# A change to a kernel

A Trainium2 kernel in Tile for eight cores. Each change is traced through the code before it is run; then its result is given, and at the end why.

## The inputs

From the reference program:

~~~python
kernel_name = 'mk_seq_preln_d1_jaxref_r8_823598'
_drawn_inputs = setup_float32
def setup_float32(seed: int=0):
    np.random.seed(seed)
    _w = jnp.asarray
    def _L0_attn_setup():
        import jax, jax.numpy as jnp
        import numpy as np
        B, S, D = (2, 256, 128)
        N_HEADS, N_KV_HEADS = (16, 4)
        HEAD_DIM = D // N_HEADS
        KV_GROUPS = N_HEADS // N_KV_HEADS
        ROPE_BASE = 10000.0
        def _apply_rope(t, cos, sin):
            t1, t2 = jnp.split(t, 2, axis=-1)
            return jnp.concatenate([t1 * cos - t2 * sin, t1 * sin + t2 * cos], axis=-1)
        key = jax.random.key(0)
        ks = jax.random.split(key, 5)
        s = 0.02
        return {'x': jax.random.normal(ks[0], (B, S, D), dtype=jnp.float32), 'wq': jax.random.normal(ks[1], (D, D), dtype=jnp.float32) * s, 'wk': jax.random.normal(ks[2], (D, N_KV_HEADS * HEAD_DIM), dtype=jnp.float32) * s, 'wv': jax.random.normal(ks[3], (D, N_KV_HEADS * HEAD_DIM), dtype=jnp.float32) * s, 'wo': jax.random.normal(ks[4], (D, D), dtype=jnp.float32) * s}
    _L0_attn_in = _L0_attn_setup()
    def _L0_ffn_setup():
        import jax, jax.numpy as jnp
        import numpy as np
        B, S, H, E, K, I = (1, 64, 128, 16, 4, 128)
        ALPHA, LIMIT = (1.702, 7.0)
        key = jax.random.key(0)
        ks = jax.random.split(key, 7)
        return {'hidden_states': jax.random.normal(ks[0], (B, S, H), jnp.float32), 'router_w': jax.random.normal(ks[1], (H, E), jnp.float32) * 0.02, 'router_b': jax.random.normal(ks[2], (E,), jnp.float32) * 0.02, 'gate_up_proj': jax.random.normal(ks[3], (E, H, 2 * I), jnp.float32) * 0.02, 'gate_up_bias': jax.random.normal(ks[4], (E, 2 * I), jnp.float32) * 0.02, 'down_proj': jax.random.normal(ks[5], (E, I, H), jnp.float32) * 0.02, 'down_bias': jax.random.normal(ks[6], (E, H), jnp.float32) * 0.02}
    _L0_ffn_in = _L0_ffn_setup()
    _d = {'L0_attn_x': _L0_attn_in['x'], 'L0_attn_wq': _L0_attn_in['wq'], 'L0_attn_wk': _L0_attn_in['wk'], 'L0_attn_wv': _L0_attn_in['wv'], 'L0_attn_wo': _L0_attn_in['wo'], 'L0_ffn_router_w': _L0_ffn_in['router_w'], 'L0_ffn_router_b': _L0_ffn_in['router_b'], 'L0_ffn_gate_up_proj': _L0_ffn_in['gate_up_proj'], 'L0_ffn_gate_up_bias': _L0_ffn_in['gate_up_bias'], 'L0_ffn_down_proj': _L0_ffn_in['down_proj'], 'L0_ffn_down_bias': _L0_ffn_in['down_bias']}
    _x0 = _d['L0_attn_x']
    _d['L0_attn_x'] = jax.random.normal(jax.random.fold_in(jax.random.key(0), 1), (8, 512, 128), dtype=_x0.dtype)
    del _x0
    return _d
def setup_float32(seed=0):
    import zlib
    import numpy as np
    out = dict(_drawn_inputs(seed))
    spreads = {}
    factors = {'L0_attn_wq': 8.0,
     'L0_attn_wk': 8.0,
     'L0_attn_wv': 8.0,
     'L0_attn_wo': 8.0,
     'L0_ffn_router_w': 3.801,
     'L0_ffn_router_b': 8.0,
     'L0_ffn_gate_up_proj': 4.154,
     'L0_ffn_gate_up_bias': 8.0,
     'L0_ffn_down_proj': 4.079,
     'L0_ffn_down_bias': 5.573}
    for name, (base, spread) in spreads.items():
        noise = np.random.default_rng([zlib.crc32(name.encode()), seed]).standard_normal(out[name].shape)
        drawn = base * np.exp(spread * noise) if base else spread * noise
        out[name] = jnp.asarray(drawn.astype(out[name].dtype))
    for name, factor in factors.items():
        out[name] = (out[name] * factor).astype(out[name].dtype)
    return out
def setup_inputs():
    return {k: jnp.asarray(v).astype(jnp.bfloat16) for k, v in setup_float32(0).items()}
~~~

## The kernel

This version passes the check below. Lines that stand in the diff are not repeated here, as marked.

~~~python
# ... lines 1 to 13 stand in the diff
def input_shard_spec():
    return {"L0_attn_x": (("core_a", "core_b", "hbm"), None, None)}
def _rope_table():
# ... lines 17 to 169 stand in the diff
            nc.vector.tensor_tensor(an[:], O[:, :, 0:8], rc[:].unsqueeze(2).to_broadcast([128, 16, 8]), op=A.mult)
# ... lines 171 to 178 stand in the diff
            mv = rot.tile([128, 2], F32, name="mv")
            rs = rot.tile([128, 1], F32, name="rs")
            nc.vector.bn_stats(st[:], x1[:, qb])
            nc.vector.bn_aggr(mv[:], st[:])
            nc.gpsimd.tensor_scalar(out=rs[:], in0=mv[:, 1:2], scalar1=1e-5, scalar2=None, op0=A.add)
            nc.gpsimd.tensor_tensor(rs[:], rs[:], nhalf[:, 0:1], op=A.pow)
# ... lines 185 to 199 stand in the diff
            lg = rot.tile([128, n, 16], F32, name="lg")
            k1 = rot.tile([128, n, 16], I32, name="k1")
            key = rot.tile([128, n, 16], F32, name="key")
            nc.vector.tensor_copy(lg[:].rearrange("p n e -> p (n e)"), L)
            bits = lg[:].bitcast(I32)
            nc.vector.tensor_scalar(out=k1[:], in0=bits, scalar1=31, scalar2=15, op0=A.arith_shift_right,
                                    op1=A.bitwise_and)
# ... lines 207 to 213 stand in the diff
            z = rot.tile([128, n, 16], F32, name="z")
# ... lines 215 to 334 stand in the diff
~~~

## The check

Each version is built for the chip and then run in the instruction-level simulator with its race detector on. The run must end, and the outputs must be finite and agree with the reference within bounds. A version can fail by a data race, a semaphore race, a deadlock, NaN or inf, wrong values, a read of memory that it has not written, or a refusal by the build. The simulator fills memory that was never written with NaN and refuses most reads of bytes that still belong to an earlier tile. Tile gives a tile its slot at its first write; tiles of one tag take their slots in the order in which the code first writes them, while other ready work may be reordered; a deadlock over slots is found when the kernel is built.

## Change 1, to the kernel above

~~~diff
--- before.py
+++ after.py
@@ -1,13 +1,13 @@
 from concourse import mybir, bass
 from concourse.dve_ops import TENSOR_ADD_SAT
 import numpy as np
-import ml_dtypes
 A = mybir.AluOpType
 F = mybir.ActivationFunctionType
 BF = mybir.dt.bfloat16
 F32 = mybir.dt.float32
 I32 = mybir.dt.int32
 AX = mybir.AxisListType
+E = mybir.EngineType
 SCALE = float(1.0 / np.sqrt(np.float32(8.0)))
 ALPHA = 1.702
 SILU_MAX = float(7.0 * ALPHA / (1.0 + np.exp(-7.0 * ALPHA)))
@@ -17,153 +17,174 @@
     inv = 1.0 / 10000.0 ** (np.arange(4, dtype=np.float32) / np.float32(4))
     ang = np.arange(512, dtype=np.float32)[:, None] * inv[None, :]
     c, s = np.cos(ang), np.sin(ang)
-    t = np.concatenate([c, c, s, s], axis=1).astype(np.float32)
+    t = np.concatenate([c, c, -s, s], axis=1).astype(np.float32)
     return np.ascontiguousarray(t.reshape(4, 128, 16).transpose(1, 0, 2)).reshape(128, 64)
 def kernel(tc, ins, outs):
     nc = tc.nc
     x, out = ins["L0_attn_x"], outs[0]
-    rope_d = nc.inline_tensor(_rope_table(), name="rope_tab")
-    tie_d = nc.inline_tensor(np.tile(15 - np.arange(16, dtype=np.int32), (128, 4)), name="tie_tab")
+    tab = np.concatenate([_rope_table().view(np.int32), np.tile(15 - np.arange(16, dtype=np.int32), (128, 2))], axis=1)
+    tab_d = nc.inline_tensor(np.ascontiguousarray(tab), name="const_tab")
     with tc.sbuf_pool(name="sb", bufs=1) as sb, tc.sbuf_pool(name="rot", bufs=4) as rot, \
-            tc.psum_pool(name="ps", bufs=1) as ps:
+            tc.sbuf_pool(name="ptp", bufs=6) as ptp, tc.psum_pool(name="ps", bufs=1) as ps, \
+            tc.manual_schedule(engines={E.Activation}):
         x_sb = sb.tile([128, 4, 128], BF, name="x_sb")
         win = sb.tile([128, 192], BF, name="win")
-        wall = sb.tile([128, 352], BF, name="wall")
+        wall = sb.tile([128, 272], BF, name="wall")
         wo_sb = sb.tile([128, 128], BF, name="wo_sb")
         gu_sb = sb.tile([128, 16, 256], BF, name="gu_sb")
         wd_sb = sb.tile([128, 16, 128], BF, name="wd_sb")
-        gub = sb.tile([16, 256], BF, name="gub")
-        db = sb.tile([16, 128], BF, name="db")
+        gubp = sb.tile([128, 256], BF, name="gubp")
+        dbp = sb.tile([128, 128], BF, name="dbp")
         rw = sb.tile([128, 16], BF, name="rw")
         rb = sb.tile([1, 16], BF, name="rb")
-        cs = sb.tile([128, 4, 16], F32, name="cs")
-        tie = sb.tile([128, 4, 16], I32, name="tie")
+        ctab = sb.tile([128, 96], I32, name="ctab")
         ident = sb.tile([128, 128], BF, name="ident")
         cmat = sb.tile([128, 128], BF, name="cmat")
-        sel = sb.tile([16, 16, 128], BF, name="sel")
+        ind = sb.tile([128, 4, 128], BF, name="ind")
         ones = sb.tile([1, 128], BF, name="ones")
-        bg = sb.tile([128, 16], F32, name="bg")
         bu = sb.tile([128, 16], F32, name="bu")
         nhalf = sb.tile([128, 4], F32, name="nhalf")
+        warm = sb.tile([1, 1], F32, name="warm")
         xT = sb.tile([128, 512], BF, name="xT")
-        qk = sb.tile([128, 4, 5, 4, 32], BF, name="qk")
-        vaug = sb.tile([128, 4, 4, 9], BF, name="vaug")
-        qT = sb.tile([128, 5, 512], BF, name="qT")
+        qk = [sb.tile([128, 5, 4, 32], BF, name=f"qk{j}") for j in range(4)]
+        vaug = [sb.tile([128, 4, 9], BF, name=f"vaug{j}") for j in range(4)]
+        qT = [sb.tile([128, 5, 128], BF, name=f"qT{j}") for j in range(4)]
         st1 = sb.tile([128, 4, 6], F32, name="st1")
         mv1 = sb.tile([128, 4, 2], F32, name="mv1")
-        ve1 = sb.tile([128, 4], F32, name="ve1")
         rs1 = sb.tile([128, 4], F32, name="rs1")
         csr = sb.tile([128, 4, 16], F32, name="csr")
         x1 = sb.tile([128, 4, 128], F32, name="x1")
-        xn2T = sb.tile([128, 512], BF, name="xn2T")
-        wT = sb.tile([16, 512], BF, name="wT")
-        a_sb = sb.tile([128, 2, 8, 512], BF, name="a_sb")
-        o_sb = sb.tile([128, 4, 128], BF, name="o_sb")
-        ev = [sb.tile([128, 8, 256], BF, name=f"ev{i}") for i in range(2)]
+        xn2T = [sb.tile([128, 128], BF, name=f"xn2T{j}") for j in range(4)]
+        wpad = sb.tile([128, 4, 4, 32], BF, name="wpad")
+        wT = [sb.tile([128, 128], BF, name=f"wT{j}") for j in range(4)]
+        a_sb = sb.tile([128, 4, 4, 512], BF, name="a_sb")
+        s_sb = sb.tile([128, 4, 4, 512], BF, name="s_sb")
+        act = sb.tile([128, 4, 16, 128], BF, name="act")
+        o01 = sb.tile([128, 2, 128], BF, name="o01")
+        o2 = sb.tile([128, 128], BF, name="o2")
+        o3 = sb.tile([128, 128], BF, name="o3")
+        ev01 = sb.tile([128, 8, 256], BF, name="ev01")
+        ev2 = sb.tile([128, 8, 128], BF, name="ev2")
+        ev3 = sb.tile([128, 8, 128], BF, name="ev3")
         SC = [ps.tile([128, 2, 512], F32, name=f"SC{i}") for i in range(2)]
-        PV = [ps.tile([128, 512], F32, name=f"PV{i}") for i in range(2)]
+        PVB = ps.tile([128, 512], F32, name="PVB")
         M0 = ps.tile([128, 512], F32, name="M0")
-        M1 = ps.tile([128, 512], F32, name="M1")
+        U = [ps.tile([128, 512], F32, name=f"U{i}") for i in range(2)]
+        cs = ctab[:, 0:64].bitcast(F32).rearrange("p (a b) -> p a b", a=4)
+        tie = ctab[:, 64:96].rearrange("p (a b) -> p a b", a=2)
         nc.sync.dma_start(out=x_sb[:], in_=x[0].rearrange("(j p) d -> p j d", p=128))
         nc.scalar.dma_start(out=win[:, 0:128], in_=ins["L0_attn_wq"][:, :])
         nc.scalar.dma_start(out=win[:, 128:160], in_=ins["L0_attn_wk"][:, :])
-        nc.scalar.dma_start(out=win[:, 160:192], in_=ins["L0_attn_wv"][:, :])
-        nc.sync.dma_start(out=cs[:].rearrange("p a b -> p (a b)"), in_=rope_d[:, :])
+        nc.sync.dma_start(out=win[:, 160:192], in_=ins["L0_attn_wv"][:, :])
+        nc.sync.dma_start(out=ctab[:], in_=tab_d[:, :])
+        nc.scalar.activation(out=warm[:], in_=nhalf[0:1, 0:1], func=F.Exp)
         nc.sync.dma_start(out=wo_sb[:], in_=ins["L0_attn_wo"][:, :])
         nc.sync.dma_start(out=rw[:], in_=ins["L0_ffn_router_w"][:, :])
         nc.sync.dma_start(out=rb[:], in_=ins["L0_ffn_router_b"][:].unsqueeze(0))
-        nc.sync.dma_start(out=gub[:], in_=ins["L0_ffn_gate_up_bias"][:, :])
-        nc.sync.dma_start(out=db[:], in_=ins["L0_ffn_down_bias"][:, :])
-        nc.sync.dma_start(out=tie[:].rearrange("p a b -> p (a b)"), in_=tie_d[:, :])
+        for r in range(4):
+            nc.sync.dma_start(out=gubp[32 * r:32 * r + 4, :], in_=ins["L0_ffn_gate_up_bias"][4 * r:4 * r + 4, :])
         for i in range(2):
             nc.sync.dma_start(out=gu_sb[:, 8 * i:8 * i + 8, :],
                               in_=ins["L0_ffn_gate_up_proj"][8 * i:8 * i + 8].rearrange("e h f -> h e f"))
+        for r in range(4):
+            nc.sync.dma_start(out=dbp[32 * r:32 * r + 4, :], in_=ins["L0_ffn_down_bias"][4 * r:4 * r + 4, :])
         nc.sync.dma_start(out=wd_sb[:], in_=ins["L0_ffn_down_proj"].rearrange("e h f -> h e f"))
+        nc.vector.memset(nhalf[:], -0.5)
+        nc.vector.memset(cmat[:], -1.0 / 128)
         nc.gpsimd.memset(ident[:], 0.0)
         nc.gpsimd.affine_select(out=ident[:], in_=ident[:], pattern=[[1, 128]], base=0, channel_multiplier=-1,
                                 compare_op=A.not_equal, fill=1.0)
-        nc.vector.memset(cmat[:], -1.0 / 128)
         nc.gpsimd.affine_select(out=cmat[:], in_=cmat[:], pattern=[[1, 128]], base=0, channel_multiplier=-1,
                                 compare_op=A.not_equal, fill=127.0 / 128)
-        nc.vector.memset(nhalf[:], -0.5)
-        nc.vector.memset(qk[:], 0.0)
-        nc.vector.memset(qk[:, :, 4, :, 8:9], 1.0)
-        nc.vector.memset(vaug[:, :, :, 8:9], 1.0)
+        for j in range(4):
+            nc.vector.memset(qk[j][:], 0.0)
+            nc.vector.memset(qk[j][:, 4, :, 8:9], 1.0)
+            nc.vector.memset(vaug[j][:, :, 8:9], 1.0)
+        nc.vector.memset(gubp[:], 0.0)
+        nc.vector.memset(dbp[:], 0.0)
         nc.vector.memset(ones[:], 1.0)
-        nc.vector.memset(sel[:], 0.0)
         for j in range(4):
             nc.vector.bn_stats(st1[:, j], x_sb[:, j])
             nc.vector.bn_aggr(mv1[:, j], st1[:, j])
-        nc.vector.tensor_scalar(out=ve1[:], in0=mv1[:, :, 1], scalar1=1e-5, scalar2=None, op0=A.add)
-        nc.gpsimd.tensor_tensor(rs1[:], ve1[:], nhalf[:], op=A.pow)
-        nc.gpsimd.affine_select(out=sel[:], in_=sel[:], pattern=[[1, 16], [0, 128]], base=0, channel_multiplier=-1,
-                                compare_op=A.not_equal, fill=1.0)
+            if j == 0 or j == 3:
+                lo = 0 if j == 0 else 1
+                nc.gpsimd.tensor_scalar(out=rs1[:, lo:j + 1], in0=mv1[:, lo:j + 1, 1], scalar1=1e-5, scalar2=None,
+                                        op0=A.add)
+                nc.gpsimd.tensor_tensor(rs1[:, lo:j + 1], rs1[:, lo:j + 1], nhalf[:, lo:j + 1], op=A.pow)
+        xTp = U[0][:].bitcast(BF)
+        xTq = U[1][:].bitcast(BF)
+        nc.tensor.transpose(xTp[:, 0:128], x_sb[:, 0], ident[:])
         nc.tensor.matmul(M0[:, 0:192], lhsT=cmat[:], rhs=win[:], start=True, stop=True)
-        xTp = M1[:].bitcast(BF)
-        for j in range(4):
-            nc.tensor.transpose(xTp[:, 128 * j:128 * j + 128], x_sb[:, j], ident[:])
-        nc.scalar.activation(out=wall[:, 0:192], in_=M0[:, 0:192], func=F.Copy)
-        nc.scalar.activation(out=xT[:], in_=xTp[:, 0:512], func=F.Copy)
+        for j in range(1, 4):
+            nc.tensor.transpose(xTq[:, 128 * j:128 * j + 128], x_sb[:, j], ident[:])
         m0h = M0[:, 0:160].rearrange("p (h d) -> p h d", d=8)
-        wrh = wall[:, 192:352].rearrange("p (h d) -> p h d", d=8)
-        nc.vector.tensor_scalar(out=wrh[:, :, 0:4], in0=m0h[:, :, 4:8], scalar1=-1.0, scalar2=None, op0=A.mult)
-        nc.vector.tensor_copy(wrh[:, :, 4:8], m0h[:, :, 0:4])
-        nc.vector.tensor_tensor(csr[:], cs[:], rs1[:].unsqueeze(2).to_broadcast([128, 4, 16]), op=A.mult)
-        for j in range(4):
+        wrh = wall[:, 0:240].rearrange("p (h d) -> p h d", d=12)
+        nc.scalar.activation(out=xT[:, 0:128], in_=xTp[:, 0:128], func=F.Copy)
+        nc.scalar.activation(out=wrh[:, :, 4:12], in_=m0h, func=F.Copy)
+        nc.vector.tensor_copy(wrh[:, :, 0:4], m0h[:, :, 4:8])
+        nc.vector.tensor_copy(wall[:, 240:272], M0[:, 160:192])
+        nc.scalar.activation(out=xT[:, 128:512], in_=xTq[:, 128:512], func=F.Copy)
+        nc.vector.tensor_tensor(csr[:, 0], cs[:, 0], rs1[:, 0:1].to_broadcast([128, 16]), op=A.mult)
+        def qkv(j, T, evac):
             P = SC[j // 2][:, j % 2]
-            nc.tensor.matmul(P[:, 0:352], lhsT=xT[:, 128 * j:128 * j + 128], rhs=wall[:], start=True, stop=True)
+            nc.tensor.matmul(P[:, 0:272], lhsT=xT[:, 128 * j:128 * j + 128], rhs=wall[:], start=True, stop=True)
+            Ph = P[:, 0:240].rearrange("p (h d) -> p h d", d=12)
             t1 = rot.tile([128, 20, 8], F32, name="t1")
             t2 = rot.tile([128, 20, 8], F32, name="t2")
-            nc.vector.tensor_tensor(t1[:], P[:, 0:160].rearrange("p (h d) -> p h d", d=8),
+            nc.vector.tensor_tensor(t1[:], Ph[:, :, 4:12],
                                     csr[:, j, 0:8].unsqueeze(1).to_broadcast([128, 20, 8]), op=A.mult)
-            nc.vector.tensor_tensor(t2[:], P[:, 192:352].rearrange("p (h d) -> p h d", d=8),
+            nc.vector.tensor_tensor(t2[:], Ph[:, :, 0:8],
                                     csr[:, j, 8:16].unsqueeze(1).to_broadcast([128, 20, 8]), op=A.mult)
-            nc.vector.tensor_tensor(qk[:, j].rearrange("p c g d -> p (c g) d")[:, :, 0:8], t1[:], t2[:], op=A.add)
-            nc.vector.tensor_scalar(out=vaug[:, j, :, 0:8], in0=P[:, 160:192].rearrange("p (h d) -> p h d", d=8),
+            nc.vector.tensor_tensor(qk[j][:].rearrange("p c g d -> p (c g) d")[:, :, 0:8], t1[:], t2[:], op=A.add)
+            nc.vector.tensor_scalar(out=vaug[j][:, :, 0:8], in0=P[:, 240:272].rearrange("p (h d) -> p h d", d=8),
                                     scalar1=rs1[:, j:j + 1], scalar2=None, op0=A.mult)
-            T = (M0 if j % 2 == 0 else M1)[:].bitcast(BF)
             for c in range(5):
-                nc.tensor.transpose(T[:, 128 * c:128 * c + 128], qk[:, j, c].rearrange("p g d -> p (g d)"), ident[:])
+                nc.tensor.transpose(T[:, 128 * c:128 * c + 128], qk[j][:, c].rearrange("p g d -> p (g d)"), ident[:])
             src = T[:, 0:640].rearrange("p (c t) -> p c t", c=5)
-            nc.scalar.activation(out=qT[:, :, 128 * j:128 * j + 128], in_=src, func=F.Copy)
-        T = M0[:].bitcast(BF)
-        gub2 = gub[:].rearrange("e (i two) -> e two i", two=2)
-        nc.tensor.transpose(T[:, 0:16], gub2[:, 0, :], ident[0:16, 0:16])
-        nc.tensor.transpose(T[:, 16:32], gub2[:, 1, :], ident[0:16, 0:16])
-        nc.vector.tensor_scalar(out=bg[:], in0=T[:, 0:16], scalar1=ALPHA, scalar2=None, op0=A.mult)
-        nc.vector.tensor_scalar(out=bu[:], in0=T[:, 16:32], scalar1=1.0, scalar2=None, op0=A.add)
+            if evac == "a":
+                nc.scalar.activation(out=qT[j][:], in_=src, func=F.Copy)
+            else:
+                nc.vector.tensor_copy(qT[j][:], src)
         units = []
         for qb in range(4):
             for kb in [qb] + list(range(qb)):
                 for gp in range(2):
                     units.append((qb, kb, gp))
         PT = {}
-        def scores(u):
-            qb, kb, gp = units[u]
-            S = SC[u % 2]
+        nsc = [0]
+        def scores(qb, kb, gp):
+            S = SC[nsc[0] % 2]
+            nsc[0] += 1
             for gi in range(2):
                 g = 2 * gp + gi
-                nc.tensor.matmul(S[:, gi], lhsT=qT[32 * g:32 * g + 9, 4, 128 * kb:128 * kb + 128],
-                                 rhs=qT[32 * g:32 * g + 9, 0:4, 128 * qb:128 * qb + 128], start=True, stop=True)
-            p = rot.tile([128, 2, 4, 128], BF, name="PT")
-            PT[u] = p
+                nc.tensor.matmul(S[:, gi], lhsT=qT[kb][32 * g:32 * g + 9, 4, :],
+                                 rhs=qT[qb][32 * g:32 * g + 9, 0:4, :], start=True, stop=True)
+            p = ptp.tile([128, 2, 4, 128], BF, name="PT")
+            PT[(qb, kb, gp)] = p
             nc.scalar.activation(out=p[:].rearrange("p a c s -> p a (c s)"), in_=S[:], func=F.Exp, scale=SCALE)
             if kb == qb:
-                pv = p[:].rearrange("p a c s -> p (a c) s")
-                nc.gpsimd.affine_select(out=pv, in_=pv, pattern=[[0, 8], [1, 128]], base=0, channel_multiplier=-1,
+                pv_ = p[:].rearrange("p a c s -> p (a c) s")
+                nc.gpsimd.affine_select(out=pv_, in_=pv_, pattern=[[0, 8], [1, 128]], base=0, channel_multiplier=-1,
                                         compare_op=A.is_ge, fill=0.0)
-        def pv(u):
-            qb, kb, gp = units[u]
+        def pv(qb, kb, gp):
+            last_kb = (qb - 1) if qb > 0 else 0
             for gi in range(2):
                 g = 2 * gp + gi
                 for c in range(4):
                     h = 4 * c + g
-                    first = (kb == qb and gp == 0 and gi == 0 and c == 0)
-                    last_kb = (qb - 1) if qb > 0 else 0
-                    nc.tensor.matmul(PV[qb % 2][:, 9 * h:9 * h + 9], lhsT=PT[u][:, gi, c], rhs=vaug[:, kb, g],
-                                     start=first, stop=(kb == last_kb), skip_group_check=True)
-        def post(qb):
-            O = PV[qb % 2][:, 0:144].rearrange("p (h d) -> p h d", d=9)
+                    nc.tensor.matmul(PVB[:, 9 * h:9 * h + 9], lhsT=PT[(qb, kb, gp)][:, gi, c], rhs=vaug[kb][:, g],
+                                     start=(kb == qb and gp == 0 and gi == 0 and c == 0), stop=(kb == last_kb),
+                                     skip_group_check=True)
+        def attend(qb):
+            us = [un for un in units if un[0] == qb]
+            for i in range(len(us) + 2):
+                if i < len(us):
+                    scores(*us[i])
+                if i >= 2:
+                    pv(*us[i - 2])
+        def post(qb, late=False):
+            cp = (lambda o, i: nc.scalar.activation(out=o, in_=i, func=F.Copy)) if late else nc.vector.tensor_copy
+            O = PVB[:, 0:144].rearrange("p (h d) -> p h d", d=9)
             rc = rot.tile([128, 16], F32, name="rc")
             nc.vector.reciprocal(rc[:], O[:, :, 8])
             an = rot.tile([128, 16, 8], BF, name="an")
@@ -171,8 +192,7 @@
             T = M0[:].bitcast(BF)
             nc.tensor.transpose(T[:, 0:128], an[:].rearrange("p h d -> p (h d)"), ident[:])
             oT = rot.tile([128, 128], BF, name="oT")
-            nc.vector.tensor_copy(oT[:], T[:, 0:128])
-            yield
+            cp(oT[:], T[:, 0:128])
             nc.tensor.matmul(M0[:, 0:128], lhsT=oT[:], rhs=wo_sb[:], start=True, stop=True)
             nc.vector.tensor_tensor(x1[:, qb], M0[:, 0:128], x_sb[:, qb], op=A.add)
             st = rot.tile([128, 6], F32, name="st")
@@ -185,15 +205,13 @@
             xn = rot.tile([128, 128], BF, name="xn")
             nc.vector.tensor_scalar(out=xn[:], in0=x1[:, qb], scalar1=mv[:, 0:1], scalar2=rs[:, 0:1],
                                     op0=A.subtract, op1=A.mult)
-            yield
             nc.tensor.transpose(T[:, 0:128], xn[:], ident[:])
-            nc.vector.tensor_copy(xn2T[:, 128 * qb:128 * qb + 128], T[:, 0:128])
-            yield
-        def router(G):
+            cp(xn2T[qb][:], T[:, 0:128])
+        def router(G, late=False):
             n = len(G)
             L = M0[:, 0:16 * n]
             for i, qb in enumerate(G):
-                nc.tensor.matmul(L[:, 16 * i:16 * i + 16], lhsT=xn2T[:, 128 * qb:128 * qb + 128], rhs=rw[:],
+                nc.tensor.matmul(L[:, 16 * i:16 * i + 16], lhsT=xn2T[qb][:], rhs=rw[:],
                                  start=(i == 0), stop=False, skip_group_check=True)
                 nc.tensor.matmul(L[:, 16 * i:16 * i + 16], lhsT=ones[:], rhs=rb[:],
                                  start=False, stop=True, skip_group_check=True)
@@ -207,7 +225,6 @@
             nc.vector.tensor_tensor(k1[:], k1[:], tie[:, 0:n], op=A.bitwise_xor)
             nc.vector.scalar_tensor_tensor(out=key[:].bitcast(I32), in0=bits, scalar=-16, in1=k1[:],
                                            op0=A.bitwise_and, op1=A.bitwise_or)
-            yield
             m8 = rot.tile([128, n, 8], F32, name="m8")
             for i in range(n):
                 nc.vector.max(m8[:, i], key[:, i])
@@ -215,120 +232,126 @@
             t = rot.tile([128, n, 16], F32, name="t")
             nc.vector.tensor_tensor(z[:], key[:], m8[:, :, 0:1].to_broadcast([128, n, 16]), op=A.subtract)
             nc.scalar.activation(out=t[:], in_=z[:], func=F.Tanh, scale=0.5)
-            yield
             d = rot.tile([128, n, 16], F32, name="d")
             nc.vector.tensor_scalar(out=d[:], in0=t[:], scalar1=-1.0, scalar2=1.0, op0=A.mult, op1=A.add)
             nc.vector.reciprocal(d[:], d[:])
             nc.vector.scalar_tensor_tensor(out=d[:], in0=t[:], scalar=1.0, in1=d[:], op0=A.add, op1=A.mult)
+            s = rot.tile([128, n], F32, name="s")
             for i in range(n):
                 nc.vector.scalar_tensor_tensor(out=d[:, i], in0=key[:, i], scalar=m8[:, i, 3:4], in1=d[:, i],
                                                op0=A.is_ge, op1=A.mult)
-            s = rot.tile([128, n], F32, name="s")
             nc.vector.tensor_reduce(out=s[:], in_=d[:], axis=AX.X, op=A.add)
             nc.vector.reciprocal(s[:], s[:])
-            w = rot.tile([128, n, 16], BF, name="w")
-            nc.vector.tensor_tensor(w[:], d[:], s[:].unsqueeze(2).to_broadcast([128, n, 16]), op=A.mult)
-            yield
             T = M0[:].bitcast(BF)
             for i, qb in enumerate(G):
-                nc.tensor.transpose(T[0:16, 128 * i:128 * i + 128], w[:, i], ident[:])
-            nc.vector.tensor_copy(wT[:, 128 * G[0]:128 * G[0] + 128 * n], T[0:16, 0:128 * n])
-            yield
+                nc.vector.tensor_scalar(out=wpad[:, qb, :, 0:4], in0=d[:, i].rearrange("p (r k) -> p r k", k=4),
+                                        scalar1=s[:, i:i + 1], scalar2=None, op0=A.mult)
+            for i, qb in enumerate(G):
+                nc.tensor.transpose(T[:, 128 * i:128 * i + 128], wpad[:, qb].rearrange("p r k -> p (r k)"), ident[:])
+                if late:
+                    nc.scalar.activation(out=wT[qb][:], in_=T[:, 128 * i:128 * i + 128], func=F.Copy)
+                else:
+                    nc.vector.tensor_copy(wT[qb][:], T[:, 128 * i:128 * i + 128])
         gu2 = gu_sb[:].rearrange("p e (i two) -> p e two i", two=2)
-        def up(G, gi, p, bank):
-            T = 128 * len(G)
-            t0 = 128 * G[0]
-            for k in range(2):
-                nc.tensor.matmul(bank[:, k * T:(k + 1) * T], lhsT=gu2[:, 2 * p + k, 1, :], rhs=xn2T[:, t0:t0 + T],
+        nU = [0]
+        def ubank():
+            nU[0] += 1
+            return U[nU[0] % 2]
+        def up(qb, q):
+            B = ubank()
+            for k in range(4):
+                nc.tensor.matmul(B[:, 128 * k:128 * k + 128], lhsT=gu2[:, 4 * q + k, 1, :], rhs=xn2T[qb][:],
                                  start=(k == 0), stop=True, skip_group_check=True)
-            nc.vector.custom_op(TENSOR_ADD_SAT, out=a_sb[:, gi, p].rearrange("p (k t) -> p k t", k=2),
-                                in0=bank.rearrange("p (k t) -> p k t", k=2),
-                                in1=bu[:, 2 * p:2 * p + 2].unsqueeze(2).to_broadcast([128, 2, T]), s0=8.0, s1=-6.0)
-        def gate(G, gi, p, bank):
-            T = 128 * len(G)
-            t0 = 128 * G[0]
-            s = rot.tile([128, 2, T], BF, name="s_g")
-            for k in range(2):
-                nc.tensor.matmul(bank[:, k * T:(k + 1) * T], lhsT=gu2[:, 2 * p + k, 0, :], rhs=xn2T[:, t0:t0 + T],
-                                 start=(k == 0), stop=True, skip_group_check=True)
-            for k in range(2):
-                nc.scalar.activation(out=s[:, k], in_=bank[:, k * T:(k + 1) * T], func=F.Silu, scale=ALPHA,
-                                     bias=bg[:, 2 * p + k:2 * p + k + 1])
-            return s
-        def comb(G, gi, p, bank, s, dn):
-            T = 128 * len(G)
-            t0 = 128 * G[0]
-            for k in range(2):
-                nc.tensor.matmul(bank[:, k * T:(k + 1) * T], lhsT=sel[:, 2 * p + k, :], rhs=wT[:, t0:t0 + T],
-                                 start=(k == 0), stop=True, skip_group_check=True)
-            s2 = rot.tile([128, 2 * T], BF, name="s2")
-            nc.vector.scalar_tensor_tensor(out=s2[:], in0=s[:].rearrange("p k t -> p (k t)"), scalar=SILU_MAX,
-                                           in1=bank, op0=A.min, op1=A.mult)
-            act = rot.tile([128, 2, T], BF, name="act")
-            nc.vector.tensor_tensor(act[:].rearrange("p k t -> p (k t)"), s2[:], a_sb[:, gi, p], op=A.mult)
-            for k in range(2):
-                for i in range(len(G)):
-                    nc.tensor.matmul(dn[:, 128 * i:128 * i + 128], lhsT=act[:, k, 128 * i:128 * i + 128],
-                                     rhs=wd_sb[:, 2 * p + k, :], start=False, stop=(p == 7 and k == 1),
-                                     skip_group_check=True)
-        def moe(G, gi, banks_g, banks_w, dn, ups=None):
-            n = len(G)
-            for i, qb in enumerate(G):
-                nc.tensor.matmul(dn[:, 128 * i:128 * i + 128], lhsT=wT[:, 128 * qb:128 * qb + 128], rhs=db[:],
-                                 start=(i == 0), stop=False, skip_group_check=True)
-            for p in range(8):
-                if ups is not None:
-                    up(G, gi, p, ups)
-                s = gate(G, gi, p, banks_g[p % 2])
-                comb(G, gi, p, banks_w[p % 2], s, dn)
-                yield
-            nc.vector.scalar_tensor_tensor(out=o_sb[:, G[0]:G[0] + n].rearrange("p j d -> p (j d)"), in0=dn[:, 0:128 * n],
-                                           scalar=1.0 / ALPHA,
-                                           in1=x1[:, G[0]:G[0] + n].rearrange("p j d -> p (j d)"),
-                                           op0=A.mult, op1=A.add)
-        nc.vector.tensor_scalar(out=db[:], in0=db[:], scalar1=ALPHA, scalar2=None, op0=A.mult)
-        G0, G1 = [0, 1], [2, 3]
-        def chain_up():
-            for p in range(8):
-                up(G0, 0, p, M1[:])
-                yield
-        NU = len(units)
-        LAG = 2
-        queue = []
-        def pull(n):
-            while queue and n > 0:
-                try:
-                    next(queue[0])
-                    n -= 1
-                except StopIteration:
-                    queue.pop(0)
-        for u in range(NU + LAG):
-            if u < NU:
-                scores(u)
-            if u >= LAG:
-                v = u - LAG
-                pv(v)
-                qb = units[v][0]
-                if v + 1 == NU or units[v + 1][0] != qb:
-                    queue.append(post(qb))
-                    if qb == G0[-1]:
-                        queue.append(router(G0))
-                        queue.append(chain_up())
-                    if qb == G1[-1]:
-                        queue.append(router(G1))
-                pull(2)
-        pull(1000)
-        for _ in moe(G0, 0, [SC[0][:, 0], SC[0][:, 1]], [SC[1][:, 0], SC[1][:, 1]], PV[0][:]):
-            pass
-        for _ in moe(G1, 1, [SC[0][:, 0], SC[0][:, 1]], [SC[1][:, 0], SC[1][:, 1]], PV[1][:], ups=M1[:]):
-            pass
-        with tc.collective(replica_groups=[list(range(8))], shared_outs=[e[:] for e in ev], sems=2) as cc:
-            for i in range(2):
-                cc.remote_dma_broadcast_einops(ev[i][:], o_sb[:, 2 * i:2 * i + 2, :].rearrange("p j d -> p (j d)"),
-                                               remote_sem=cc.sems[i], repeat="R p f -> S p R f")
-            for i in range(2):
-                cc.wait_inc(cc.sems[i], 16, acquire=[ev[i][:]])
+            nc.vector.custom_op(TENSOR_ADD_SAT, out=a_sb[:, qb, q].rearrange("p (k t) -> p k t", k=4),
+                                in0=B[:].rearrange("p (k t) -> p k t", k=4),
+                                in1=bu[:, 4 * q:4 * q + 4].unsqueeze(2).to_broadcast([128, 4, 128]), s0=8.0, s1=-6.0)
+        gub2 = gubp[:].rearrange("e (i two) -> e two i", two=2)
+        def gates(qb):
+            for q in range(4):
+                nc.tensor.matmul(SC[q // 2][:, q % 2], lhsT=gub2[32 * q:32 * q + 4, 0, :],
+                                 rhs=ind[32 * q:32 * q + 4].rearrange("p e t -> p (e t)"),
+                                 start=True, stop=False, skip_group_check=True)
+            for q in range(4):
+                for k in range(4):
+                    nc.tensor.matmul(SC[q // 2][:, q % 2, 128 * k:128 * k + 128], lhsT=gu2[:, 4 * q + k, 0, :],
+                                     rhs=xn2T[qb][:], start=False, stop=True, skip_group_check=True)
+                if q % 2 == 1:
+                    nc.scalar.activation(out=s_sb[:, qb, q - 1:q + 1], in_=SC[q // 2][:], func=F.Silu, scale=ALPHA)
+        def comb(qb, q, pool_b):
+            B = ubank()
+            for k in range(4):
+                nc.tensor.matmul(B[:, 128 * k:128 * k + 128], lhsT=ind[32 * q:32 * q + 4, k, :],
+                                 rhs=wT[qb][32 * q:32 * q + 4, :], start=(k == 0), stop=True, skip_group_check=True)
+            s2 = rot.tile([128, 512], BF, name="s2")
+            nc.vector.scalar_tensor_tensor(out=s2[:], in0=s_sb[:, qb, q], scalar=SILU_MAX, in1=B[:],
+                                           op0=A.min, op1=A.mult)
+            (nc.gpsimd if pool_b else nc.vector).tensor_tensor(
+                act[:, qb, 4 * q:4 * q + 4].rearrange("p k t -> p (k t)"), s2[:], a_sb[:, qb, q], op=A.mult)
+        def down(qb, dn, o):
+            nc.tensor.matmul(dn, lhsT=wT[qb][:], rhs=dbp[:], start=True, stop=False, skip_group_check=True)
+            for e in range(16):
+                nc.tensor.matmul(dn, lhsT=act[:, qb, e], rhs=wd_sb[:, e, :], start=False, stop=(e == 15),
+                                 skip_group_check=True)
+            nc.vector.scalar_tensor_tensor(out=o, in0=dn, scalar=1.0 / ALPHA, in1=x1[:, qb], op0=A.mult, op1=A.add)
+        with tc.collective(replica_groups=[list(range(8))], shared_outs=[ev01[:], ev2[:], ev3[:]], sems=3) as cc:
+            Mb, U0b, U1b = M0[:].bitcast(BF), U[0][:].bitcast(BF), U[1][:].bitcast(BF)
+            qkv(0, Mb, "a")
+            nc.vector.tensor_tensor(csr[:, 1:4], cs[:, 1:4], rs1[:, 1:4].unsqueeze(2).to_broadcast([128, 3, 16]),
+                                    op=A.mult)
+            attend(0)
+            qkv(1, U0b, "v")
+            attend(1)
+            qkv(2, U1b, "v")
+            qkv(3, U0b, "v")
+            post(0)
+            nc.gpsimd.memset(ind[:], 0.0)
+            for r in range(4):
+                nc.gpsimd.affine_select(out=ind[:], in_=ind[:], pattern=[[-1, 4], [0, 128]], base=-32 * r,
+                                        channel_multiplier=1, compare_op=A.not_equal, fill=1.0)
+            nc.gpsimd.memset(wpad[:], 0.0)
+            nc.gpsimd.tensor_scalar(out=dbp[:], in0=dbp[:], scalar1=ALPHA, scalar2=None, op0=A.mult)
+            nc.tensor.transpose(U1b[:, 0:128], gub2[:, 1, :], ident[:])
+            nc.vector.tensor_scalar(out=bu[:].rearrange("p (r k) -> p r k", k=4),
+                                    in0=U1b[:, 0:128].rearrange("p (r k) -> p r k", k=32)[:, :, 0:4],
+                                    scalar1=1.0, scalar2=None, op0=A.add)
+            attend(2)
+            post(1)
+            router([0, 1])
+            for qb in (0, 1):
+                for q in range(4):
+                    up(qb, q)
+            gates(0)
+            gates(1)
+            post(2)
+            attend(3)
+            for qb in (0, 1):
+                for q in range(4):
+                    comb(qb, q, q % 2 == 1)
+                down(qb, M0[:, 0:128], o01[:, qb])
+            cc.remote_dma_broadcast_einops(ev01[:], o01[:].rearrange("p j d -> p (j d)"), remote_sem=cc.sems[0],
+                                           repeat="R p f -> S p R f")
+            router([2])
+            for q in range(4):
+                up(2, q)
+            gates(2)
+            post(3, late=True)
+            router([3], late=True)
+            for q in range(4):
+                comb(2, q, q % 2 == 1)
+            down(2, M0[:, 0:128], o2[:])
+            cc.remote_dma_broadcast_einops(ev2[:], o2[:], remote_sem=cc.sems[1], repeat="R p f -> S p R f")
+            gates(3)
+            for q in range(4):
+                up(3, q)
+            for q in range(4):
+                comb(3, q, False)
+            down(3, M0[:, 0:128], o3[:])
+            cc.remote_dma_broadcast_einops(ev3[:], o3[:], remote_sem=cc.sems[2], repeat="R p f -> S p R f")
+            cc.wait_inc(cc.sems[0], 16, acquire=[ev01[:]])
+            cc.wait_inc(cc.sems[1], 16, acquire=[ev2[:]])
+            cc.wait_inc(cc.sems[2], 16, acquire=[ev3[:]])
         o = out.rearrange("r (j p) d -> j p r d", p=128)
-        for i in range(2):
-            for jj in range(2):
-                (nc.sync if jj == 0 else nc.scalar).dma_start(out=o[2 * i + jj], in_=ev[i][:, :, 128 * jj:128 * jj + 128])
+        for jj in range(2):
+            nc.sync.dma_start(out=o[jj], in_=ev01[:, :, 128 * jj:128 * jj + 128])
+        nc.sync.dma_start(out=o[2], in_=ev2[:])
+        nc.sync.dma_start(out=o[3], in_=ev3[:])
~~~

### Trace

1. The diff in order.
   - Header: `ml_dtypes` goes, `E` arrives.
   - Rope table: its sin part becomes `-s, s`, joined with the tie table into one `ctab` [128, 96].
   - Pools: `ptp` with 6 buffers is new, and `manual_schedule` covers Activation.
   - Tiles: `gubp`, `dbp` [128, ..] replace `gub`, `db`. `ind`, `warm`, `wpad`, `act`, `s_sb` are new. `qk`, `vaug`, `qT`, `xn2T`, `wT` are split per block. PSUM has `SC` x2, one `PVB`, `M0`, `U` x2.
   - Loads and memsets: reordered, with `nc.scalar.activation(out=warm[:], in_=nhalf[0:1, 0:1], func=F.Exp)` among the loads.
   - Projection: `wall` is packed 12 columns per head.
   - Attention: `attend`, `pv` into `PVB`, `post` as a plain function.
   - Router, `up`, `gates`, `comb`, `down`: per block, with experts at partitions 32q..32q+3.
   - Tail: a collective over three event buffers and three semaphores.

2. PSUM space: each `SC` tile is 2 x 512 x 4 = 4096 bytes, two banks, so four for both. `PVB`, `M0`, `U0`, `U1` bring the count to 8. Exactly 8 banks exist. SBUF's larger tiles are `a_sb`, `s_sb`, `act` at 16 KiB each, `PT` at 6 x 2 KiB, `gu_sb` 8 KiB, `wd_sb` 4 KiB and event buffers 8 KiB. These leave ample room below 208 KiB.

3. Rope. `wrh` is [240] as 20 heads of 12: columns 4:12 hold the head (x1, x2), and columns 0:4 hold x2. So `Ph[:, :, 0:8]` is (x2, x1). Multiplied by `csr[:, j, 8:16]` = (-s, s) it gives (-s x2, s x1). Added to (c x1, c x2) this is the rotation. V sits at 240:272 in both `wall` and `P`. The packing holds.

4. The warm-up activation. Who writes `nhalf[0:1, 0:1]` before its read? The read is issued after `nc.sync.dma_start(out=ctab[:], ...)`. The only writer is `nc.vector.memset(nhalf[:], -0.5)`, further down, after the `wd_sb` load. No earlier line writes `nhalf`; its tile() call alone gives no bytes. Tile derives dependencies from code order, so the read followed by the memset is a write-after-read edge: the memset waits for the activation, not the other way round. Activation is also held in written order by `manual_schedule`. Therefore the first access to `nhalf` is a read of a tile that nothing has written, on every schedule. No line closes it. That `warm` is never used does not remove the read.

5. `gubp`. Does the bias survive? The four DMAs `out=gubp[32 * r:32 * r + 4, :]` come first in the code, then `nc.vector.memset(gubp[:], 0.0)` over all 128 partitions. The write-after-write edge puts the memset last. At r = 0, rows 0..3 become zero; at r = 3, rows 96..99 too. `gates` then adds a zero gate bias, and `bu` becomes 1.0 without the up bias. The reference has biases scaled by 8 x 0.02 = 0.16. `dbp` gets the same treatment: DMA, then memset, then the ALPHA scaling of zeros. The three expert biases are lost.

6. `PVB`. Is the block's result read before the next block overwrites it? `pv` writes `PVB[:, 9 * h:9 * h + 9]`, with no dependence on qb. The order in the collective is attend(0), qkv(1), attend(1), qkv(2), qkv(3), post(0). For qb = 1, the first matmul has kb == qb, gp = gi = c = 0, so `start=True`. By the Trainium skill's PSUM page this clears the written bits of the bank on the quadrants it writes, so the following matmuls overwrite. post(0) then reads block 1's attention. attend(2) precedes post(1), so post(1) reads block 2's. post(2) stands before attend(3), and post(3) after it; those two read their own. Blocks 0 and 1 come out finite but wrong.

7. Row tiles. `scores` uses K = 9 at partitions 32g, with gi = 0 and 1 in different banks of `S`. The skill's PSUM page forbids different row tiles in one bank at once; here the banks differ. In `comb`, q and q + 1 alternate between `U[0]` and `U[1]`, and q + 2 follows the Vector read of its bank. In `gates`, the four bias matmuls go to four different banks, and the full-height matmuls later share all rows with them. No conflict shows.

8. Expert indicator: `ind` is filled with 1 where p - 32r - e = 0, so row 32q + k selects expert 4q + k. `wpad[:, qb, :, 0:4]` is transposed to rows 32r + k of `wT`, with the other columns zeroed by the earlier `memset(wpad)`. Indices agree for q = 0 and q = 3 (rows 96..99). `tie[:, 0:n]` has n at most 2, against a table of 2.

9. Slots. `PT` has 6 buffers and a lag of two, so at most about three are live. The `rot` tags have 4 buffers, each consumed within its function. Activation in written order: attend's exps depend on TensorE scores that precede them in the code, and `gates` depends on `xn2T[qb]` from an earlier post. No cycle appears.

10. Engine legality: GpSimd touches `ident`, `rs1`, `ind`, `wpad`, `dbp`, `act`, `s2`, `a_sb`, all in SBUF. Semaphores: three, each waited on once for 16 after its own broadcast; nothing else increments them.

11. Weighing. Three faults are certain: the unwritten `nhalf` read, the wiped biases, and the single `PVB` overwritten before post(0) and post(1). The last two show only when outputs are compared. The first is met at the start of the program, by one of the first Activation instructions. The forecast is a failure on a read of memory never written, with wrong values behind it.

Verdict before the run: it reads memory that it has not written, or goes out of bounds (chance of passing: 2 in 100).

### Result

The version read memory that it had not written, or went out of bounds.

~~~text
concourse.bass_interp.WorkerFailure: Worker process crashed during simulation: 1 (exit code 1), 2 (exit code 1), 3 (exit code 1), 4 (exit code 1), 5 (exit code 1), 8 (exit code 1)
Worker 1 raised RuntimeError: Attempt to read data for sbuf tensor nhalf_124 (id: 22) accessed memory that's uninitialized
(The other workers' errors are in this exception's `raised`, and on stderr.)
~~~

## Trying a fix

Step 4 found it: `nhalf_124` is the tile `nhalf`, read by the `warm` activation before its memset. A repair that keeps this read must write it first. Steps 5 and 6 found faults in `gubp`, `dbp` and `PVB`; the patch orders those too.

~~~diff
--- before.py
+++ after.py
@@ -78,8 +78,11 @@
         nc.sync.dma_start(out=win[:, 160:192], in_=ins["L0_attn_wv"][:, :])
         nc.sync.dma_start(out=ctab[:], in_=tab_d[:, :])
+        nc.vector.memset(nhalf[:], -0.5)
         nc.scalar.activation(out=warm[:], in_=nhalf[0:1, 0:1], func=F.Exp)
         nc.sync.dma_start(out=wo_sb[:], in_=ins["L0_attn_wo"][:, :])
         nc.sync.dma_start(out=rw[:], in_=ins["L0_ffn_router_w"][:, :])
         nc.sync.dma_start(out=rb[:], in_=ins["L0_ffn_router_b"][:].unsqueeze(0))
+        nc.vector.memset(gubp[:], 0.0)
+        nc.vector.memset(dbp[:], 0.0)
         for r in range(4):
             nc.sync.dma_start(out=gubp[32 * r:32 * r + 4, :], in_=ins["L0_ffn_gate_up_bias"][4 * r:4 * r + 4, :])
@@ -90,5 +93,4 @@
             nc.sync.dma_start(out=dbp[32 * r:32 * r + 4, :], in_=ins["L0_ffn_down_bias"][4 * r:4 * r + 4, :])
         nc.sync.dma_start(out=wd_sb[:], in_=ins["L0_ffn_down_proj"].rearrange("e h f -> h e f"))
-        nc.vector.memset(nhalf[:], -0.5)
         nc.vector.memset(cmat[:], -1.0 / 128)
         nc.gpsimd.memset(ident[:], 0.0)
@@ -101,6 +103,4 @@
             nc.vector.memset(qk[j][:, 4, :, 8:9], 1.0)
             nc.vector.memset(vaug[j][:, :, 8:9], 1.0)
-        nc.vector.memset(gubp[:], 0.0)
-        nc.vector.memset(dbp[:], 0.0)
         nc.vector.memset(ones[:], 1.0)
         for j in range(4):
@@ -300,9 +300,9 @@
                                     op=A.mult)
             attend(0)
+            post(0)
             qkv(1, U0b, "v")
             attend(1)
             qkv(2, U1b, "v")
             qkv(3, U0b, "v")
-            post(0)
             nc.gpsimd.memset(ind[:], 0.0)
             for r in range(4):
@@ -315,6 +315,6 @@
                                     in0=U1b[:, 0:128].rearrange("p (r k) -> p r k", k=32)[:, :, 0:4],
                                     scalar1=1.0, scalar2=None, op0=A.add)
+            post(1)
             attend(2)
-            post(1)
             router([0, 1])
             for qb in (0, 1):
~~~

The memset of `nhalf` now precedes its first read, the zeros of `gubp` and `dbp` precede their loads, and each `post` reads `PVB` before the next `attend` writes it. No tile, bank or count is added. The moved `post` calls use `M0`, free after `qkv(0, Mb, "a")`, and need only loaded data, `ident`, `nhalf` and their own block. The risk left is a fault in the long collective section or in the Activation order that the early stop hid. Chance of passing: 80 in 100.

The patched version passed the check.

The run confirms that the patched version, which was not run on a chip, passes the check. It does not prove the `gubp`, `dbp` and `PVB` hunks one by one. The patch cures the faults and keeps the single `PVB`. It sets an order: `warm` and the bias loads wait for Vector memsets, and attend(1) and attend(2) write `PVB` only after the earlier `post` has read it. `warm` could instead move below the old `nhalf` memset.

## Why change 1 failed

The deciding rule, that a read such as this activation's needs an earlier write in code order, comes from the code and the message. Before the change the only printed reader of `nhalf` ahead of the blocks, the `rs1` power step, stood after its memset; `gub` and `db` were loaded with no memset after them; and `PV[qb % 2]` gave neighbouring blocks different banks.

For this read alone only the checker objects: `warm` is read by no line, and the later `rs1` power steps come after the memset in either version. On a chip the activation would take whatever bytes lie there. The failing version would still go wrong on a chip through its wiped biases and overwritten `PVB`; this is read from the code, for the run stopped before any output was compared.

The trace in hindsight. The forecast was right, by the right cause. Step 4 decided it, and it holds.

Of the three faults, the message settles only step 4's. Steps 5 and 6 rest on the code, since no output of the failing version was compared. Step 10's list of what GpSimd touches is incomplete: `cmat`, `nhalf`, `mv1`, `mv`, `rs` and the `PT` tiles belong to it too, all in SBUF, so its conclusion stands. The patched version has neither fault: the zeroing of `gubp` and `dbp` stands before their loads, post(0) follows attend(0) directly, and post(1) stands before attend(2). Step 9's slot count and step 7's bank reasoning were not contradicted by the passing run, which settles nothing about a chip.

To carry over. When a change adds an early dummy instruction or reorders set-up lines, find for each operand the writer that comes earlier in the code; a memset further down becomes a later write, and over a DMA's target it also erases the load. When two buffers become one, put each block's reader ahead of the next block's writer.
